# A change to a kernel

A Trainium2 kernel in raw Bass. Each change is traced through the code before it is run; then its result is given, and at the end why.

## The inputs

From the reference program:

~~~python
kernel_name = 'mk_seq_postln_d2_jaxref_r8_1ad02a'
~~~

The reference program's inputs, by name, type and shape:

~~~text
L0_attn_x: float32 [4, 512, 256]
L0_attn_Wq: float32 [256, 256]
L0_attn_Wk: float32 [256, 256]
L0_attn_Wv: float32 [256, 256]
L0_attn_Wo: float32 [256, 256]
L0_attn_Wb: float32 [256, 16]
L0_ffn_amp_w: float32 [256, 256]
L0_ffn_amp_b: float32 [256]
L0_ffn_ph_w: float32 [256, 256]
L0_ffn_ph_b: float32 [256]
L0_ffn_ent_w: float32 [2, 256, 1024]
L0_ffn_ent_b: float32 [2, 1024]
L0_ffn_ent_pw: float32 [2, 1024, 256]
L0_ffn_ent_pb: float32 [2, 256]
L0_ffn_path_w: float32 [2, 2, 256, 256]
L0_ffn_path_b: float32 [2, 2, 256]
L0_ffn_phase: float32 [2, 2, 256]
L0_ffn_ln3_g: float32 [2, 256]
L0_ffn_ln3_b: float32 [2, 256]
L0_ffn_ln4_g: float32 [2, 256]
L0_ffn_ln4_b: float32 [2, 256]
L1_attn_c_attn_w: float32 [288, 256]
L1_attn_c_attn_b: float32 [288]
L1_attn_c_proj_w: float32 [256, 256]
L1_attn_c_proj_b: float32 [256]
L1_ffn_Wg: float32 [256, 8]
L1_ffn_W: float32 [8, 256, 256]
L1_ffn_b: float32 [8, 256]
~~~

## The kernel

This version passes the check below. Parts that the changes do not touch are left out, as marked.

~~~python
from contextlib import ExitStack
import numpy as np
import concourse.bass as bass
from concourse import mybir
ALU = mybir.AluOpType
ACT = mybir.ActivationFunctionType
AX = mybir.AxisListType
F32 = mybir.dt.float32
BF16 = mybir.dt.bfloat16
P = 128
B, N, D, H = 4, 512, 256, 16
HD = D // H
KD = D // P
R = 32
NT = N // R
G4 = 4
NG = NT // G4
HG = H // 4
CH = 16
EPS_L2, EPS_LN = 1e-6, 1e-5
SCALE = HD ** -0.5
SLOT = 32
NGRP = B * HG
E = 8
PI = float(np.pi)
class Ctx:
    pass
def semaphores(nc, ctx, prefix):
    held = []
    ctx.callback(lambda: (nc.clear_and_free_semaphores(held), nc.all_engine_barrier()))
    def sem(name):
        held.append(nc.alloc_semaphore(prefix + name))
        return held[-1]
    return sem
def bcast(ap, dims):
    return bass.AP(tensor=ap.tensor, offset=ap.offset, ap=[list(ap.ap[0])] + [list(d) for d in dims])
def rows_bcast(dram, offset, n):
    return bass.AP(tensor=dram.tensor, offset=dram.offset + offset, ap=[[0, P], [1, n]])
def phase_qkv(nc, g):
    with ExitStack() as ctx:
        sb = lambda n, s, d=F32: ctx.enter_context(nc.sbuf_tensor(n, s, d))
        sem = semaphores(nc, ctx, "")
        WC = 3 * D + H
        w = sb("l0_wqkvb", [P, KD, WC])
        xT = sb("l0_xT", [P, G4, KD, P])
        qk = g.QKR
        t1 = sb("rope_t1", [P, G4, 2 * D])
        t2 = sb("rope_t2", [P, G4, 2 * D])
        qp = sb("q_slot_rows", [P, G4, H, 32])
        QKT = [g.rows32k[:, 8 * 2 * D:].rearrange("p (x b i) -> p x b i", x=8, b=B), sb("q_kb_T", [P, 8, B, P])]
        cosT, sinT = sb("rope_cos", [P, NT, HD]), sb("rope_sin", [P, NT, HD])
        ss = sb("k_sumsq", [P, G4, H])
        ld_x, ld_w, ld_c = sem("x_loaded"), sem("w_loaded"), sem("consts_loaded")
        xT_ps, xT_sb = sem("xT_in_psum"), sem("xT_in_sbuf")
        qk_ps, v_ps, qk_sb, v_sb = sem("qk_in_psum"), sem("v_in_psum"), sem("qk_in_sbuf"), sem("v_in_sbuf")
        bexp, beta_ok = sem("beta_exp"), sem("beta_steps")
        pad_ok, cos_ok, sin_ok, rot_ok = sem("pads_filled"), sem("cos_product"), sem("sin_product"), sem("rotated")
        sq_ok, ss_ok, rs_ok, kn_ok, kb_ok, kr_ok = (sem("k_squared"), sem("k_sums"), sem("k_rsqrt"), sem("kn_rows"), sem("kb_slot_rows"), sem("k_rows"))
        heads_st = g.heads_st
        op_ps, kk_sb, qt_sb = sem("operandT_psum"), sem("kT_and_kbT_sbuf"), sem("qT_sbuf")
# ... lines 61 to 66 stand in the diff
                sp.dma_start(g.X[R * b:R * b + R, :, :], x_d[b].rearrange("(c i) d -> i c d", i=R)).then_inc(ld_x, 16)
            sp.dma_start(g.idf[:, :], g.ident_d).then_inc(ld_c, 16)
# ... lines 69 to 81 stand in the diff
                act.dma_start(w[:, :, j * D:(j + 1) * D], wd.rearrange("(k p) n -> p k n", p=P)).then_inc(ld_w, 16)
            act.dma_start(w[:, :, 3 * D:], g.Wb.rearrange("(k p) n -> p k n", p=P)).then_inc(ld_w, 16)
            def transposed(c):
                act.wait_ge(xT_ps, c + 1)
                if c >= G4:
                    act.wait_ge(v_ps, c - G4 + 1)
                nc.scalar.copy(xT[:, c % G4, :, :], ps[:, c % 2, 0:KD * P].rearrange("p (k m) -> p k m", k=KD)).then_inc(xT_sb, 1)
            def rows(c):
                act.wait_ge(qk_ps, c + 1)
                if c >= 8 and c % G4 == 0:
                    act.wait_ge(kn_ok, c // G4 - 1)
                nc.scalar.copy(qk[:, c % 8, :], ps[:, 2 + c % 2, :]).then_inc(qk_sb, 1)
            def operands(c):
                q, o = c // G4, c % G4 * R
                act.wait_ge(op_ps, 2 * c + 2)
                nc.scalar.copy(g.KT[:, :, c, :], ps[:, 6, :].rearrange("p (g m) -> p g m", g=HG)).then_inc(kk_sb, 1)
                if q >= 2 and c % G4 == 0:
                    act.wait_ge(heads_st[q % 2], 16 * 5 * (q // 2))
                nc.scalar.copy(QKT[q % 2][:, 4:8, :, o:o + R], ps[:, 6, :].rearrange("p (x b i) -> p x b i", x=4, b=B)).then_inc(kk_sb, 1)
            for q in range(NG + 1):
                for j in range(G4):
                    if q < NG:
                        transposed(q * G4 + j)
                        rows(q * G4 + j)
                if q < NG:
                    act.wait_ge(v_sb, (q + 1) * G4)
                    gs = slice(q * G4, (q + 1) * G4)
                    nc.scalar.activation(g.beta[:, gs, :], g.beta[:, gs, :], ACT.Exp, scale=-1.0).then_inc(bexp, 1)
                if q >= 1:
                    for j in range(G4):
                        operands((q - 1) * G4 + j)
                if q >= 1:
                    act.wait_ge(kn_ok, q)
                    nc.scalar.copy(g.VK[:, (q - 1) * G4:q * G4, :, HD:2 * HD], g.KBP[:, (q - 1) * G4:q * G4, :, 0:HD]).then_inc(kr_ok, 1)
                if q < NG:
# ... lines 117 to 122 stand in the diff
            nc.vector.memset(g.eps[:, 1:2], EPS_L2).then_inc(pad_ok, 1)
            nc.vector.memset(qp[:, :, :, :], 0.0).then_inc(pad_ok, 1)
            def evac(c):
                dve.wait_ge(v_ps, c + 1)
                nc.vector.tensor_copy(g.VK[:, c, :, 0:HD], ps[:, 4 + c % 2, 0:D].rearrange("p (h e) -> p h e", h=H))
                nc.vector.tensor_copy(g.beta[:, c, :], ps[:, 4 + c % 2, D:D + H]).then_inc(v_sb, 1)
            def group(q):
                gs = slice(q * G4, (q + 1) * G4)
                rs = slice(q % 2 * G4, q % 2 * G4 + G4)
                be = g.beta[:, gs, :]
                dve.wait_ge(bexp, q + 1)
                nc.vector.tensor_scalar(be, be, 0.5, 0.5, ALU.mult, ALU.add).then_inc(beta_ok, 1)
                dve.wait_ge(qk_sb, (q + 1) * G4)
                if q == 0:
                    dve.wait_ge(ld_c, 48)
                else:
                    dve.wait_ge(rot_ok, 2 * q)
                t1v = t1[:, :, :].rearrange("p c (h e) -> p c h e", e=HD)
                qv = qk[:, rs, :].rearrange("p c (h e) -> p c h e", e=HD)
                cv = bcast(cosT[:, gs, :], [[HD, G4], [0, 2 * H], [1, HD]])
                nc.vector.tensor_tensor(t1v, qv, cv, ALU.mult).then_inc(cos_ok, 1)
                dve.wait_ge(beta_ok, 2 * q + 1)
                nc.vector.reciprocal(be, be).then_inc(beta_ok, 1)
                dve.wait_ge(sq_ok, q + 1)
                if q:
                    dve.wait_ge(kn_ok, q)
                nc.vector.tensor_reduce(ss[:, :, :], t2[:, :, D:].rearrange("p c (h e) -> p c h e", e=HD), AX.X, ALU.add).then_inc(ss_ok, 1)
                dve.wait_ge(sin_ok, 4 * (q + 1))
                dve.wait_ge(cos_ok, q + 1)
                nc.vector.tensor_tensor(qk[:, rs, D:], t1[:, :, D:], t2[:, :, D:], ALU.add).then_inc(rot_ok, 1)
                dve.wait_ge(rs_ok, 2 * q + 1)
                nc.vector.reciprocal(ss[:, :, :], ss[:, :, :]).then_inc(rs_ok, 1)
                dve.wait_ge(pad_ok, 3)
                if q:
                    dve.wait_ge(op_ps, 2 * q * G4 - 1)
                nc.vector.tensor_tensor(qp[:, :, :, HD:2 * HD], t1v[:, :, 0:H, :], t2[:, :, 0:D].rearrange("p c (h e) -> p c h e", e=HD), ALU.add).then_inc(rot_ok, 1)
            def q_operands(c):
                q, o = c // G4, c % G4 * R
                dve.wait_ge(op_ps, 2 * c + 1)
                if q >= 2 and c % G4 == 0:
                    dve.wait_ge(heads_st[q % 2], 16 * 5 * (q // 2))
                nc.vector.tensor_copy(QKT[q % 2][:, 0:4, :, o:o + R], ps[:, 7, :].rearrange("p (x b i) -> p x b i", x=4, b=B)).then_inc(qt_sb, 1)
            for q in range(NG + 1):
                if q < NG:
                    for j in range(G4):
                        evac(q * G4 + j)
                if q >= 1:
                    for j in range(G4):
                        q_operands((q - 1) * G4 + j)
                if q < NG:
                    group(q)
        @block.gpsimd
        def _(pool):
            def group(q):
                gs = slice(q * G4, (q + 1) * G4)
                rs = slice(q % 2 * G4, q % 2 * G4 + G4)
                qv = qk[:, rs, :].rearrange("p c (h e) -> p c h e", e=HD)
                t2v = t2[:, :, :].rearrange("p c (h e) -> p c h e", e=HD)
                pool.wait_ge(qk_sb, (q + 1) * G4)
                if q:
                    pool.wait_ge(rot_ok, 2 * q)
                nc.gpsimd.tensor_tensor(t2[:, :, D:], qk[:, rs, D:], qk[:, rs, D:], ALU.mult).then_inc(sq_ok, 1)
                for h in (0, H):
                    if h:
                        pool.wait_ge(ss_ok, q + 1)
                    for lo, hi in ((0, 8), (8, 0)):
                        sv = bcast(sinT[:, gs, lo:lo + 8], [[HD, G4], [0, H], [1, 8]])
                        nc.gpsimd.tensor_tensor(t2v[:, :, h:h + H, lo:lo + 8], qv[:, :, h:h + H, hi:hi + 8], sv, ALU.mult).then_inc(sin_ok, 1)
                pool.wait_ge(rs_ok, 2 * q + 2)
                pool.wait_ge(rot_ok, 2 * q + 1)
                kv = qk[:, rs, D:].rearrange("p c (h e) -> p c h e", e=HD)
                nc.gpsimd.tensor_tensor(g.KBP[:, gs, :, 0:HD], kv, bcast(ss[:, :, :], [[H, G4], [1, H], [0, HD]]), ALU.mult).then_inc(kn_ok, 1)
                pool.wait_ge(kn_ok, q + 1)
                pool.wait_ge(beta_ok, 2 * q + 2)
                nc.gpsimd.tensor_tensor(g.KBP[:, gs, :, HD:2 * HD], g.KBP[:, gs, :, 0:HD], bcast(g.beta[:, gs, :], [[H, G4], [1, H], [0, HD]]), ALU.mult).then_inc(kb_ok, 1)
            pool.wait_ge(ld_c, 48)
            for q in range(NG):
                group(q)
        @block.tensor
        def _(pe):
# ... lines 203 to 210 left out
            def project(c):
# ... lines 212 to 220 left out
                for k in range(KD):
                    last = nc.tensor.matmul(ps[:, 4 + c % 2, 0:D + H], xT[:, c % G4, k, :], w[:, k, 2 * D:], start=(k == 0), stop=(k == KD - 1))
                last.then_inc(v_ps, 1)
            def operands(c):
                q, j = c // G4, c % G4
                def heads(n, src):
                    for x in range(HG):
                        last = nc.tensor.transpose(ps[:, 6 + n % 2, x * P:(x + 1) * P], src[:, 4 * x:4 * x + 4, :].rearrange("p h e -> p (h e)"), g.idf[:, :])
# ... lines 229 to 234 left out
                if c >= 1:
                    pe.wait_ge(kk_sb, 2 * c)
# ... lines 237 to 245 left out
            for j in range(G4):
                operands((NG - 1) * G4 + j)
def phase_delta(nc, g):
# ... lines 249 to 251 left out
    with ExitStack() as both:
        sb = lambda n, s, d=F32: both.enter_context(nc.sbuf_tensor(n, s, d))
        VA = sb("v_new", [P, NV, H, 2 * HD])
        IS = sb("eye_and_state", [P, 2, B, 2, 2, HD])
        eye, minus, half = sb("slot_eye", [P, 2 * HD]), sb("slot_minus_one", [P, 2]), sb("half_rows", [P, 2])
        delta_blocks(nc, g, ps, UW, VA, IS, eye, minus, half)
        delta_scan(nc, g, ps, UW, VA, IS, minus, half, NV, NB2)
def delta_blocks(nc, g, ps, UW, VA, IS, eye, minus, half):
    with ExitStack() as ctx:
        sb = lambda n, s, d=F32: ctx.enter_context(nc.sbuf_tensor(n, s, d))
        sem = semaphores(nc, ctx, "")
        AT = g.AT
        L = sb("block_A", [P, CH, H, CH])
        T = sb("block_inv", [P, CH, H, CH])
        tmp = sb("update", [P, 64 * CH])
        bl, bh = sb("block_beta", [P, CH, H]), sb("block_beta_by_slot", [P, CH, H])
        ND, NQ = 3, NT // 4
        TD = [t.rearrange("p (c x h i) -> p c x h i", c=2, x=2 * B, h=H) for t in (g.rows32k[:, 0:2 * P * H], g.rows32k[:, 2 * P * H:4 * P * H],
                                                                                  L[:, :, :, :].rearrange("p j h i -> p (j h i)"))]
        gram_ps, l_ok, bl_ok, bh_ok, la_ok, t_init, t_step = (sem("gram_psum"), sem("block_A_loaded"), sem("block_beta_loaded"), sem("block_beta_sorted"),
# ... lines 272 to 274 left out
        ld, start_ok = sem("chain_consts_loaded"), sem("chain_start")
        td_zero, td_ld, uw_ps = sem("inv_diagonals_zeroed"), [sem(f"inv_diagonal_loaded{i}") for i in range(ND)], sem("uw_psum")
        block = ctx.enter_context(nc.Block())
        def diagonal(copy, c, b):
            r = slice(R * b, R * b + R)
            src = ps[r, 4 * (c % 2):4 * (c % 2) + 4, :].rearrange("p j (q m) -> p j q m", q=HG)[:, :, :, R * b:R * b + R].rearrange("p j q (f m) -> p j q f m", f=2)
            return copy(AT[r, c, :, :, :, :].rearrange("p f j q m -> p j q f m"), src)
        def uw_rows(copy, c):
            return copy(UW[:, :, c, :], ps[:, c % 4, :].rearrange("p (q m) -> p q m", q=HG))
        def load_blocks(eng, q, hf):
            eng.wait_ge(gram_st[q], 16)
            for b in range(B):
                p0 = 2 * NT * b + 8 * q + hf
                src = bass.AP(tensor=g.gram_d.tensor, offset=((R * b + CH * hf) * NT + 4 * q) * 2 * CH * H + hf * CH * H,
                              ap=[[2 * CH * H, 4], [NT * 2 * CH * H, CH], [1, CH * H]])
                eng.dma_start(L[p0:p0 + 7:2, :, :, :].rearrange("p j h i -> p j (h i)"), src).then_inc(l_ok, 16)
        def load_inverse(eng, n, hf):
            if n < ND:
                eng.wait_ge(td_zero, 1 if n < 2 else 2)
            else:
                eng.wait_ge(uw_ps, 2 * (n - ND) + 2)
            eng.wait_ge(inv_st, 16)
            for b in range(B):
                r0, p0 = R * b + CH * hf, 2 * NT * b + 4 * n + hf
                src = bass.AP(tensor=g.inv_d.tensor, offset=p0 * CH * CH * H, ap=[[CH * H, CH], [2 * CH * CH * H, 2], [1, CH * H]])
                eng.dma_start(TD[n % ND][r0:r0 + CH, :, 2 * b + hf, :, :].rearrange("p c h i -> p c (h i)"), src).then_inc(td_ld[n % ND], 16)
        @block.tensor
        def _(pe):
            for c in range(NT):
# ... lines 304 to 306 left out
                for gq in range(HG):
                    for j in range(4):
                        kt = g.KT[SLOT * j:SLOT * j + HD, gq, c, :]
                        last = nc.tensor.matmul(ps[:, 4 * (c % 2) + j, gq * P:(gq + 1) * P], kt, kt, start=True, stop=True)
                last.then_inc(gram_ps, 1)
            for i in range(2):
                pe.wait_ge(at_ok[i], 2 * NT)
            for c in range(NT):
                n = c // 2
                if c % 2 == 0:
                    pe.wait_ge(td_ld[n % ND], 16 * 8 * (n // ND + 1))
                if c >= 4:
                    pe.wait_ge(uw_ok[c % 2], c // 2 - 1)
                for gq in range(HG):
                    for j in range(4):
                        last = nc.tensor.matmul(ps[SLOT * j:SLOT * j + SLOT, c % 4, gq * P:(gq + 1) * P], g.VK[:, c, 4 * gq + j, :],
                                                TD[n % ND][:, c % 2, :, HG * j + gq, :], start=True, stop=True)
                last.then_inc(uw_ps, 1)
        @block.vector
        def _(dve):
            dve.wait_ge(g.heads_st[0], 16 * 5 * NG // 2)
            for c in range(NT):
                dve.wait_ge(gram_ps, c + 1)
                for b in range(2):
                    diagonal(nc.vector.tensor_copy, c, b).then_inc(at_ok[0], 1)
            dve.wait_ge(l_ok, 16 * 2 * B * NQ)
            dve.wait_ge(bh_ok, 1)
            for j in range(0, CH, 4):
                lj = L[:, j:j + 4, :, j + 1:].rearrange("p j h i -> p (j h) i")
                nc.vector.tensor_tensor(lj, lj, bcast(bh[:, j:j + 4, :], [[1, 4 * H], [0, CH - 1 - j]]), ALU.mult).then_inc(la_ok, 1)
            dve.wait_ge(t_init, CH + 1)
            for j in range(CH - 1):
                n_m, n_i = j + 1, CH - 1 - j
                t = bcast(tmp[:, :], [[H * n_i, n_m], [n_i, H], [1, n_i]])
                a = bcast(L[:, j, :, j + 1:], [[0, n_m], [CH, H], [1, n_i]])
                tj = bcast(T[:, 0:1, :, j:j + 1], [[H * CH, n_m], [CH, H], [0, n_i]])
                ti = T[:, 0:n_m, :, j + 1:]
                if j == 0:
                    dve.wait_ge(la_ok, CH // 4)
                if j:
                    dve.wait_ge(t_step, 2 * j)
                nc.vector.tensor_tensor(t, a, tj, ALU.mult).then_inc(t_step, 1)
                dve.wait_ge(t_step, 2 * j + 1)
                nc.vector.tensor_tensor(ti, ti, t, ALU.subtract).then_inc(t_step, 1)
            for c in range(0, NT, 2):
                dve.wait_ge(uw_ps, c + 1)
                uw_rows(nc.vector.tensor_copy, c).then_inc(uw_ok[0], 1)
        @block.scalar
        def _(act):
            act.wait_ge(g.heads_st[0], 16 * 5 * NG // 2)
            for c in range(NT):
                act.wait_ge(gram_ps, c + 1)
                for b in range(2, B):
                    diagonal(nc.scalar.copy, c, b).then_inc(at_ok[1], 1)
                if c % 4 == 3 and c > 3:
                    load_blocks(act, c // 4 - 1, 1)
            load_blocks(act, NQ - 1, 1)
            for n in range(ND):
                load_inverse(act, n, 1)
            for c in range(1, NT, 2):
                act.wait_ge(uw_ps, c + 1)
                uw_rows(nc.scalar.copy, c).then_inc(uw_ok[1], 1)
                if c // 2 + ND < NT // 2:
                    load_inverse(act, c // 2 + ND, 1)
        @block.gpsimd
        def _(pool):
            for i in range(2):
                pool.wait_ge(g.heads_st[i], 16 * 5 * NG // 2)
            nc.gpsimd.memset(T[:, :, :, :], 0.0).then_inc(t_init, 1)
            pool.wait_ge(t_init, 1)
            for m in range(CH):
                nc.gpsimd.memset(T[:, m, :, m], 1.0).then_inc(t_init, 1)
            pool.wait_ge(bl_ok, 16 * 2 * B)
            nc.gpsimd.tensor_copy(bh[:, :, :].rearrange("p i (j q) -> p i j q", j=4), bl[:, :, :].rearrange("p i (q j) -> p i j q", j=4)).then_inc(bh_ok, 1)
            nc.gpsimd.memset(VA[:, :, :, :], 1.0).then_inc(start_ok, 1)
            pool.wait_ge(ld, 48)
            for f in range(2):
                for q in range(2):
                    nc.gpsimd.tensor_copy(IS[:, f, :, :, q, :], bcast(eye[:, :], [[0, B], [HD, 2], [1, HD]])).then_inc(start_ok, 1)
            pool.wait_ge(l_ok, 16 * 2 * B * NQ)
            nc.gpsimd.memset(g.rows32k[:, :], 0.0).then_inc(td_zero, 1)
            pool.wait_ge(t_step, 2 * (CH - 1))
# ... lines 389 to 409 stand in the diff
            for n in range(NT // 2):
                load_inverse(sp, n, 0)
            sp.wait_ge(ld, 48)
def delta_scan(nc, g, ps, UW, VA, IS, minus, half, NV, NB2):
    with ExitStack() as ctx:
        sem = semaphores(nc, ctx, "")
        mask_ld, ones_ok = sem("mask_loaded"), sem("ones_rows")
        g.maskq = g.forever.enter_context(nc.sbuf_tensor("mask_q_rows", [P, N], F32, side="right"))
        g.QS, g.KS = (g.ring.enter_context(nc.sbuf_tensor(n, [P, g.NS, HG, N], F32, side="right")) for n in ("q_heads", "kb_heads"))
        is_ok, vn_ps, vn_ok, su_ps = ([sem(f"{n}{f}") for f in range(2)] for n in ("eye_and_state", "v_new_psum", "v_new_rows", "state_psum"))
        va_out = [sem(f"v_new_stored{i}") for i in range(NV)]
        block = ctx.enter_context(nc.Block())
        VO = 2 * 2 * HD
        @block.tensor
        def _(pe):
            for s in range(NB2):
                c = s // 2
                for f in range(2):
                    if s:
                        pe.wait_ge(is_ok[f], 2 * s)
                    for q in range(2):
                        for x in range(2):
                            for b in range(B):
                                last = nc.tensor.matmul(ps[R * b:R * b + R, 4 * f + x, VO + 2 * HD * q:VO + 2 * HD * (q + 1)],
                                                        UW[64 * x:64 * x + 64, 2 * f + q, c, R * b:R * b + R], IS[64 * x:64 * x + 64, f, b, :, q, :], start=True, stop=True)
                    last.then_inc(vn_ps[f], 1)
                if s + 1 < NB2:
                    for f in range(2):
                        pe.wait_ge(vn_ok[f], s + 1)
                        for q in range(2):
                            for x in range(2):
                                h0 = 4 * (2 * f + q) + 2 * x
                                for b in range(B):
                                    last = nc.tensor.matmul(ps[64 * x:64 * x + 64, 4 * f + b, 0:VO].rearrange("p (j q e) -> p j q e", j=2, q=2)[:, :, q, :],
                                                            g.KBP[R * b:R * b + R, c, h0:h0 + 2, :].rearrange("p h e -> p (h e)"), VA[R * b:R * b + R, s % NV, h0:h0 + 2, 0:HD],
                                                            start=True, stop=True)
                        last.then_inc(su_ps[f], 1)
        @block.vector
        def _(dve):
            for s in range(1, NB2):
                for f in range(2):
                    if s > 1:
                        dve.wait_ge(is_ok[f], 2 * s - 2)
                    dve.wait_ge(su_ps[f], s)
                    for j in range(2):
                        st = IS[:, f, :, j, :, :].rearrange("p b q e -> p b (q e)")
                        nc.vector.scalar_tensor_tensor(out=st, in0=ps[:, 4 * f:4 * f + 4, 2 * HD * j:2 * HD * (j + 1)], scalar=minus[:, j:j + 1], in1=st,
                                                       op0=ALU.mult, op1=ALU.add).then_inc(is_ok[f], 1)
        @block.scalar
        def _(act):
            for s in range(NB2):
                for f in range(2):
                    act.wait_ge(vn_ps[f], s + 1)
                    if s >= NV:
                        act.wait_ge(va_out[s % NV], 16 * B * (s // NV))
                    nc.scalar.activation(VA[:, s % NV, 8 * f:8 * f + 8, 0:HD].rearrange("p (q x j) e -> p q x j e", q=2, x=2),
                                         ps[:, 4 * f:4 * f + 2, VO:2 * VO].rearrange("p x (q j e) -> p q x j e", q=2, j=2), ACT.Copy,
                                         scale=half[:, s % 2:s % 2 + 1]).then_inc(vn_ok[f], 1)
        @block.gpsimd
        def _(pool):
            nc.gpsimd.memset(g.KS[:, :, :, :], 1.0).then_inc(ones_ok, 1)
            for i in range(2):
                pool.wait_ge(g.heads_st[i], 16 * 5 * NG // 2)
            pool.wait_ge(ones_ok, 1)
            for b in range(g.NS):
                pool.wait_ge(vn_ok[1], (25, NB2 - 1, NB2)[b])
                load_heads(pool, g, b)
        @block.sync
        def _(sp):
            sp.dma_start(g.maskq[:, :], g.maskq_d).then_inc(mask_ld, 16)
            for s in range(NB2):
                c, hf = s // 2, s % 2
                for f in range(2):
                    sp.wait_ge(vn_ok[f], s + 1)
                for b in range(B):
                    i0, r0 = R * (c % 4) + CH * hf, R * b + CH * hf
                    sp.dma_start(g.VN[i0:i0 + CH, b, c // 4, :], VA[r0:r0 + CH, s % NV, :, :].rearrange("p h e -> p (h e)")).then_inc(va_out[s % NV], 16)
            for i in range(NV):
                sp.wait_ge(va_out[i], 16 * B * len(range(i, NB2, NV)))
            sp.wait_ge(mask_ld, 16)
# ... lines 490 to 505 left out
def load_heads(eng, g, b):
    s = b % g.NS
    for x, dst, r0, n in [(0, g.QS, 0, P)] + [(1, g.KS, SLOT * j + HD, HD) for j in range(4)]:
        eng.dma_start(dst[r0:r0 + n, s, :, :], g.heads_d[x, r0:r0 + n].rearrange("p (x b n) -> p x b n", x=HG, b=B)[:, :, b, :]).then_inc(g.heads_ld[b], 16)
def phase_attention(nc, g, name, OT, QT, KT, streamed, max_row, va):
    with ExitStack() as ctx:
        sb = lambda n, s, d=F32: ctx.enter_context(nc.sbuf_tensor(f"{name}_{n}", s, d))
# ... lines 513 to 527 left out
        def _(sp):
            if streamed:
                for b in range(g.NS, B):
                    sp.wait_ge(e_ps, 2 * UNITS * HG * (b - g.NS + 1))
                    load_heads(sp, g, b)
        @block.tensor
        def _(pe):
            def scoresT(G, u, i, part):
                b, gq, j = G // HG, G % HG, 2 * (u % 2) + i
# ... lines 537 to 545 left out
                r = slice(SLOT * j, SLOT * j + SLOT)
# ... lines 547 to 549 left out
            def rows(G, u, i, part):
                b, gq, j = G // HG, G % HG, 2 * (u % 2) + i
# ... lines 552 to 558 left out
                r = slice(SLOT * j, SLOT * j + SLOT)
# ... lines 560 to 567 left out
            def pv(G, kb, o):
                b, gq = G // HG, G % HG
# ... lines 570 to 574 left out
                for j in range(4):
                    last = nc.tensor.matmul(ps[SLOT * j:SLOT * j + SLOT, PV_BANK, kb * P:N], va(b, kb, 4 * gq + j), PT[:, G % 2, j, o:o + w], start=(kb == 0), stop=(kb == 3))
# ... lines 577 to 596 left out
        def _(dve):
            nc.vector.memset(mx[:, :, :, :], 0.0).then_inc(zero_ok, 1)
            dve.wait_ge(zero_ok, 1)
            for n, (G, u) in enumerate(ROW_ORDER):
                b, gq = G // HG, G % HG
                dve.wait_ge(row_ps, n + 1)
                if u < UNITS:
                    h0 = 2 * (u % 2)
                    for t, o in ROWS[u]:
                        w = (t + 1) * P
                        for i in range(2):
                            out = mx[:, G % 2, t, SLOT * (h0 + i) + max_row:SLOT * (h0 + i) + max_row + 1]
# ... lines 609 to 616 left out
        def _(act):
            def out_group(G):
                b, gq = G // HG, G % HG
                act.wait_ge(pv_ok, G + 1)
                nc.scalar.copy(OT[:, gq, :, R * b:R * b + R], ps[:, PV_BANK, :].rearrange("p (c i) -> p c i", c=NT)).then_inc(ot_sb, 1)
# ... lines 622 to 642 left out
class LayerNorm:
    def __init__(self, nc, ctx, name, eps):
        self.nc = nc
        sb = lambda n, s: ctx.enter_context(nc.sbuf_tensor(f"{name}_{n}", s, F32))
# ... lines 647 to 680 left out
def phase_out_proj(nc, g, name, OT, load_w, bias):
    with ExitStack() as ctx:
        sb = lambda n, s, d=F32: ctx.enter_context(nc.sbuf_tensor(f"{name}_{n}", s, d))
        sem = semaphores(nc, ctx, f"{name}_")
        ps = g.ps
        rec = sb("inv_sum", [P, 2, H])
        on = sb("heads", [P, 2, D])
# ... lines 688 to 698 left out
        def _(pe):
            def rows(c):
                if c >= 2:
                    pe.wait_ge(on_ok, c - 1)
                for q in range(HG):
# ... lines 704 to 730 left out
        def _(dve):
            def heads(c):
# ... lines 733 to 735 left out
                v = ps[:, c % 2, :].rearrange("p (h e) -> p h e", h=H)
                nc.vector.reciprocal(rec[:, c % 2, :], v[:, :, HD]).then_inc(rec_ok, 1)
                dve.wait_ge(rec_ok, c + 1)
                nc.vector.tensor_tensor(on[:, c % 2, :].rearrange("p (h e) -> p h e", h=H), v[:, :, 0:HD],
                                        bcast(rec[:, c % 2, :], [[1, H], [0, HD]]), ALU.mult).then_inc(on_ok, 1)
# ... lines 741 to 775 left out
def alloc_ffn_weights(nc, g, ctx):
    F4 = 4 * D
    sb = lambda n, s: ctx.enter_context(nc.sbuf_tensor(f"wt_{n}", s, F32))
# ... lines 779 to 799 left out
def phase_weights(nc, g):
    F4 = 4 * D
    KF = F4 // P
    with ExitStack() as ctx:
        sb = lambda n, s, d=F32: ctx.enter_context(nc.sbuf_tensor(f"wt_{n}", s, d))
# ... lines 805 to 808 left out
        ld, ldp = g.ffn_ld, g.phase_ld
# ... lines 810 to 816 left out
        def _(dve):
            p0, p1 = ph[:, 0, :], ph[:, 1, :]
# ... lines 819 to 825 left out
            step(nc.vector.tensor_scalar(kk[:, :], p0, 1.0 / (2 * PI), None, ALU.mult))
# ... lines 827 to 831 left out
            for cc in (c1, c2, c3):
                step(nc.vector.scalar_tensor_tensor(out=p0, in0=kk[:, :], scalar=-cc, in1=p0, op0=ALU.mult, op1=ALU.add))
            step(nc.vector.tensor_scalar(p0, p0, 3.1415925, -3.1415925, ALU.min, ALU.max))
            step(nc.vector.scalar_tensor_tensor(out=p1, in0=p0, scalar=-1.0, in1=p0, op0=ALU.mult, op1=ALU.min))
            step(nc.vector.tensor_scalar(p1, p1, PI / 2, None, ALU.add))
            dve.wait_ge(sin_ok, 1)
            step(nc.vector.tensor_tensor(p0, p0, p1, ALU.add))
            dve.wait_ge(ld, 16 * NLD)
            for l in range(2):
                mod = [p0[:, (2 * l + q) * D:(2 * l + q + 1) * D] for q in range(2)]
# ... lines 842 to 844 left out
            step(nc.vector.tensor_tensor(pb[:, :], pb[:, :], p0, ALU.mult))
# ... lines 846 to 864 left out
        def _(pe):
            pe.wait_ge(ld, 16 * NLD)
# ... lines 867 to 887 left out
def phase_ffn(nc, g):
    with ExitStack() as ctx:
        sb = lambda n, s, d=F32: ctx.enter_context(nc.sbuf_tensor(f"ffn_{n}", s, d))
# ... lines 891 to 907 left out
        def _(pe):
            def xpose(n):
                if n >= 2:
                    pe.wait_ge(t_sb, n - 1)
                if n < NT:
                    src = g.X[:, n, :]
                elif n < 2 * NT:
                    pe.wait_ge(h0_ok, 2 * ((n - NT) // G4 + 1))
                    src = Hh[:, n - NT, :]
                else:
                    pe.wait_ge(h_ok, n - 2 * NT + 1)
                    src = Hh[:, n % NT, :]
                for k in range(KD):
                    last = nc.tensor.transpose(ps[:, n % 2, k * P:(k + 1) * P], src[:, k * P:(k + 1) * P], g.idf[:, :])
# ... lines 922 to 945 left out
        def _(act):
# ... lines 947 to 958 left out
            for q in range(NG):
# ... lines 960 to 964 left out
            for q in range(NG):
# ... lines 966 to 980 left out
        def _(dve):
# ... lines 982 to 985 left out
            for q in range(NG):
# ... lines 987 to 1024 left out
        def _(pool):
            for q in range(NG):
# ... lines 1027 to 1053 left out
def load_l1_qkv(sp, g):
# ... lines 1055 to 1063 left out
    for j in range(4):
        for x in range(HG + 1):
            o = HD * (4 * x + j) if x < HG else D
            sp.dma_start(g.qk_bias[SLOT * j:SLOT * j + HD, x:x + 1], bass.AP(tensor=cb.tensor, offset=o, ap=[[1, HD], [1, 1]])).then_inc(g.l1_ld, 16)
    sp.dma_start(g.v_bias[:, :], rows_bcast(cb, D + HD, HD)).then_inc(g.l1_ld, 16)
    sp.dma_start(g.cpb[:, :], rows_bcast(d["L1_attn_c_proj_b"], 0, D)).then_inc(g.l1_ld, 16)
L1_LOADS = 5 + 4 * (HG + 1) + 2
def phase_l1_qkv(nc, g):
    with ExitStack() as ctx:
        sb = lambda n, s, d=F32: ctx.enter_context(nc.sbuf_tensor(f"l1q_{n}", s, d))
# ... lines 1074 to 1076 left out
        wq, wv = sb("c_attn_slotsT", [P, KD, HG + 1, 4, SLOT]), sb("c_attn_vT", [P, KD, HD])
        xT = sb("xT", [P, KD, B, N])
        ld = g.l1_ld
# ... lines 1080 to 1082 left out
        NU = (HG + 1) * B
        @block.tensor
        def _(pe):
            pe.wait_ge(ld, 16 * L1_LOADS)
            for j in range(5):
# ... lines 1088 to 1090 left out
                for k in range(KD):
                    src = ca[0:n, j, k * P:(k + 1) * P] if j < 3 else cp[:, j - 3, k * P:(k + 1) * P]
                    last = nc.tensor.transpose(ps[:, j % 2, k * P:k * P + n], src, g.idf[0:n, 0:n])
# ... lines 1094 to 1102 left out
            for b in range(B):
# ... lines 1104 to 1108 left out
            for u in range(NU):
                b, x = u // (HG + 1), u % (HG + 1)
# ... lines 1111 to 1116 left out
        def _(act):
            act.wait_ge(pad_ok, 1)
            for j in range(5):
                act.wait_ge(w_ps, j + 1)
                src = ps[:, j % 2, 0:KD * P].rearrange("p (k m) -> p k m", k=KD)
                if j < 2:
                    nc.scalar.copy(wq[:, :, 2 * j:2 * j + 2, :, 0:HD].rearrange("p k x j e -> p k (x j) e"), src.rearrange("p k (h e) -> p k h e", e=HD)).then_inc(w_sb, 1)
                elif j == 2:
                    nc.scalar.copy(wq[:, :, HG, :, 0:HD], bass.AP(tensor=src.tensor, offset=src.offset, ap=[list(src.ap[0]), [P, KD], [0, 4], [1, HD]]))
                    nc.scalar.copy(wv[:, :, :], src[:, :, HD:2 * HD]).then_inc(w_sb, 2)
                else:
                    nc.scalar.copy(g.cpT[:, :, (j - 3) * P:(j - 2) * P], src).then_inc(w_sb, 1)
            for c in range(NT):
                act.wait_ge(t_ps, c + 1)
                nc.scalar.copy(xT[:, :, :, c * R:(c + 1) * R], ps[:, 2 + c % 2, 0:KD * P].rearrange("p (k b i) -> p k b i", k=KD, b=B)).then_inc(t_sb, 1)
            for u in range(NU):
                b, x = u // (HG + 1), u % (HG + 1)
                act.wait_ge(q_ps, u + 1)
                dst = g.QT1[:, x, b, :] if x < HG else g.KT1[:, b, :]
# ... lines 1136 to 1143 left out
def phase_moe(nc, g):
    with ExitStack() as ctx:
        sb = lambda n, s, d=F32: ctx.enter_context(nc.sbuf_tensor(f"moe_{n}", s, d))
# ... lines 1147 to 1153 left out
        order = sb("order", [P, E])
# ... lines 1155 to 1166 left out
        def _(sp):
            for c in range(NT):
                sp.wait_ge(ln.y_ok, c + 1)
                for b in range(B):
                    sp.dma_start(g.out[b, c * R:(c + 1) * R, :], g.X[R * b:R * b + R, c, :]).then_inc(st, 16)
            sp.wait_ge(st, 16 * B * NT)
        @block.tensor
        def _(pe):
# ... lines 1175 to 1205 left out
            for q in range(NG):
# ... lines 1207 to 1211 left out
            pe.wait_ge(ct_sb, NG)
# ... lines 1213 to 1217 left out
        def _(act):
# ... lines 1219 to 1223 left out
            for q in range(NG):
# ... lines 1225 to 1280 left out
def program(nc, g, upto=99):
    with ExitStack() as ctx:
        sb = lambda n, s, d=F32: ctx.enter_context(nc.sbuf_tensor(n, s, d))
# ... lines 1284 to 1290 left out
        g.heads_st = [ctx.enter_context(nc.semaphore(f"heads_stored{i}")) for i in range(2)]
        g.beta_st = ctx.enter_context(nc.semaphore("beta_stored"))
        g.heads_ld = [ctx.enter_context(nc.semaphore(f"heads_loaded{i}")) for i in range(B)]
        g.ring = ExitStack()
        rows32k = g.rows32k = sb("rows_32k", [P, NT * 2 * D])
        g.QKR = rows32k[:, :].rearrange("p (c n) -> p c n", c=NT)
        g.AT = rows32k[:, :].rearrange("p (c f j q m) -> p c f j q m", c=NT, f=2, j=4, q=HG)
        g.VN = rows32k[:, :].rearrange("p (b k n) -> p b k n", b=B, k=4)
        with ExitStack() as c2:
            sb2 = lambda n, s, d=F32: c2.enter_context(nc.sbuf_tensor(n, s, d))
            g.VK = sb2("v_and_k_rows", [P, NT, H, 2 * HD])
            g.KBP = sb2("kb_slot_rows", [P, NT, H, SLOT])
            g.KT = sb2("kT", [P, HG, NT, P])
            g.beta = sb2("beta", [P, NT, H])
# ... lines 1305 to 1311 left out
        g.qk_bias, g.v_bias = sb("qk_bias", [P, HG + 1]), sb("v_bias", [P, HD])
        g.l1_ld, g.ffn_ld, g.phase_ld = (ctx.enter_context(nc.semaphore(n)) for n in ("l1_params_loaded", "ffn_params_loaded", "ffn_phase_loaded"))
        with ExitStack() as c2:
            OT = c2.enter_context(nc.sbuf_tensor("l0_heads_out", [P, HG, NT, P], F32))
# ... lines 1316 to 1340 left out
        with ExitStack() as c2:
            sb2 = lambda n, s, d=F32: c2.enter_context(nc.sbuf_tensor(n, s, d))
            OT = sb2("l1_heads_out", [P, HG, NT, P])
            g.cpT, g.VA1 = sb2("c_projT", [P, KD, D]), sb2("v1_rows", [P, B * 4, 2 * HD])
            with ExitStack() as c3:
                g.QT1 = c3.enter_context(nc.sbuf_tensor("l1_q_heads", [P, HG, B, N], F32, side="right"))
                g.KT1 = c3.enter_context(nc.sbuf_tensor("l1_k_heads", [P, B, N], F32, side="right"))
# ... lines 1348 to 1361 left out
def consts():
    low = np.float32(-3e38)
    q, k = np.arange(P)[:, None], np.arange(P)[None, :]
    slot, slot_head = np.arange(P)[:, None] % SLOT, np.arange(P)[:, None] // SLOT
# ... lines 1366 to 1369 left out
    lay = lambda a: np.ascontiguousarray(np.tile(a.reshape(NT, R, HD).transpose(1, 0, 2), (B, 1, 1)), dtype=np.float32)
    return {
        "ident": np.eye(P, dtype=np.float32),
        "maskq": np.concatenate([np.zeros((P, N - P), np.float32), np.where(k > q, low, np.float32(0))], 1),
        "chain": np.concatenate([np.where((slot < HD) & (slot_head % 2 == head) & (slot == col), 1, 0), np.where((slot_head % 2 == np.arange(2)[None, :]) & (slot >= HD), -1, 0),
                                 np.arange(P)[:, None] % R // CH == np.arange(2)[None, :]], 1).astype(np.float32),
        "ones": np.ones((1, N), np.float32),
        "slot_one": np.tile((np.arange(P)[:, None] % SLOT == HD) & (np.arange(HG + 1)[None, :] == HG), 1).astype(np.float32),
# ... lines 1378 to 1383 left out
def build(nc, arrays, upto=99):
# ... lines 1385 to 1388 left out
    g.ident_d, g.maskq_d, g.slot_one_d, g.chain_d, g.ones_d, g.cos_d, g.sin_d = (d[n] for n in ("ident", "maskq", "slot_one", "chain", "ones", "cos", "sin"))
    g.out = nc.dram_tensor("out_0_dram", (B, N, D), F32, kind="ExternalOutput").ap()
    scratch = lambda n, s, t: nc.dram_tensor(n, s, t, kind="Internal").ap()
    g.heads_d = scratch("heads_scratch", (2, P, HG * B * N), F32)
    g.gram_d, g.inv_d = scratch("gram_scratch", (P, NT, 2 * CH * H), F32), scratch("inverse_scratch", (P, CH * H * CH), F32)
    g.beta_d = scratch("beta_scratch", (P, NT * H), F32)
# ... lines 1395 to 1404 left out
~~~

## The check

Each version is built for the chip and then run in the instruction-level simulator with its race detector on. The run must end, and the outputs must be finite and agree with the reference within bounds. A version can fail by a data race, a semaphore race, a deadlock, NaN or inf, wrong values, a read of memory that it has not written, or a refusal by the build. The simulator fills memory that was never written with NaN and refuses most reads of bytes that still belong to an earlier tile.

## Change 1, to the kernel above

~~~diff
--- before.py
+++ after.py
@@ -61,6 +61,9 @@
         ps = g.ps
         x_d = g.x_in
         block = ctx.enter_context(nc.Block())
+        def store_heads(eng, q, x, r0, n):
+            eng.dma_start(g.heads_d[x, r0:r0 + n].rearrange("p (x b n) -> p (x b) n", x=HG, b=B)[:, :, q * P:(q + 1) * P],
+                          QKT[q % 2][r0:r0 + n, 4 * x:4 * x + 4, :, :].rearrange("p x b n -> p (x b) n")).then_inc(heads_st[q % 2], 16)
         @block.sync
         def _(sp):
             for b in range(B):
@@ -69,13 +72,14 @@
             sp.dma_start(cosT[:, :, :], g.cos_d).then_inc(ld_c, 16)
             sp.dma_start(sinT[:, :, :], g.sin_d).then_inc(ld_c, 16)
             for q in range(NG):
+                if q == NG - 1:
+                    sp.wait_ge(beta_ok, 2 * NG)
+                    sp.dma_start(g.beta_d, g.beta[:, :, :].rearrange("p c h -> p (c h)")).then_inc(g.beta_st, 16)
                 sp.wait_ge(qt_sb, G4 * (q + 1))
+                store_heads(sp, q, 0, 0, P)
                 sp.wait_ge(kk_sb, 2 * G4 * (q + 1))
-                for x, r0, n in [(0, 0, P)] + [(1, SLOT * j + HD, HD) for j in range(4)]:
-                    sp.dma_start(g.heads_d[x, r0:r0 + n].rearrange("p (x b n) -> p (x b) n", x=HG, b=B)[:, :, q * P:(q + 1) * P],
-                                 QKT[q % 2][r0:r0 + n, 4 * x:4 * x + 4, :, :].rearrange("p x b n -> p (x b) n")).then_inc(heads_st[q % 2], 16)
-            sp.wait_ge(beta_ok, 2 * NG)
-            sp.dma_start(g.beta_d, g.beta[:, :, :].rearrange("p c h -> p (c h)")).then_inc(g.beta_st, 16)
+                for j in range(4 if q < NG - 1 else 2):
+                    store_heads(sp, q, 1, SLOT * j + HD, HD)
         @block.scalar
         def _(act):
             for j, wd in enumerate((g.Wq, g.Wk, g.Wv)):
@@ -117,6 +121,9 @@
                     act.wait_ge(ss_ok, q + 1)
                     act.wait_ge(pad_ok, 3)
                     nc.scalar.activation(ss[:, :, :], ss[:, :, :], ACT.Sqrt, bias=g.eps[:, 1:2]).then_inc(rs_ok, 1)
+            act.wait_ge(kk_sb, 2 * G4 * NG)
+            for j in (2, 3):
+                store_heads(act, NG - 1, 1, SLOT * j + HD, HD)
         @block.vector
         def _(dve):
             nc.vector.memset(g.eps[:, 0:1], EPS_LN).then_inc(pad_ok, 1)
@@ -389,21 +396,26 @@
             nc.gpsimd.memset(L[:, :, :, :], 0.0).then_inc(td_zero, 1)
         @block.sync
         def _(sp):
-            sp.wait_ge(g.beta_st, 16)
-            for b in range(B):
-                for hf in range(2):
-                    src = bass.AP(tensor=g.beta_d.tensor, offset=(R * b + CH * hf) * NT * H, ap=[[H, NT], [NT * H, CH], [1, H]])
-                    p0 = 2 * NT * b + hf
-                    sp.dma_start(bl[p0:p0 + 2 * NT - 1:2, :, :], src).then_inc(bl_ok, 16)
-            sp.dma_start(eye[:, :], g.chain_d[:, 0:2 * HD]).then_inc(ld, 16)
-            sp.dma_start(minus[:, :], g.chain_d[:, 2 * HD:2 * HD + 2]).then_inc(ld, 16)
-            sp.dma_start(half[:, :], g.chain_d[:, 2 * HD + 2:2 * HD + 4]).then_inc(ld, 16)
+            def load_consts(sp):
+                for i in range(2):
+                    sp.wait_ge(g.heads_st[i], 16 * 5 * NG // 2)
+                sp.wait_ge(g.beta_st, 16)
+                for b in range(B):
+                    for hf in range(2):
+                        src = bass.AP(tensor=g.beta_d.tensor, offset=(R * b + CH * hf) * NT * H, ap=[[H, NT], [NT * H, CH], [1, H]])
+                        p0 = 2 * NT * b + hf
+                        sp.dma_start(bl[p0:p0 + 2 * NT - 1:2, :, :], src).then_inc(bl_ok, 16)
+                sp.dma_start(eye[:, :], g.chain_d[:, 0:2 * HD]).then_inc(ld, 16)
+                sp.dma_start(minus[:, :], g.chain_d[:, 2 * HD:2 * HD + 2]).then_inc(ld, 16)
+                sp.dma_start(half[:, :], g.chain_d[:, 2 * HD + 2:2 * HD + 4]).then_inc(ld, 16)
             for q in range(NQ):
                 for i in range(2):
                     sp.wait_ge(at_ok[i], 8 * (q + 1))
                 sp.dma_start(g.gram_d[:, 4 * q:4 * q + 4, :], AT[:, 4 * q:4 * q + 4, :, :, :, :].rearrange("p c f j q m -> p c (f j q m)")).then_inc(gram_st[q], 16)
                 if q:
                     load_blocks(sp, q - 1, 0)
+                else:
+                    load_consts(sp)
             load_blocks(sp, NQ - 1, 0)
             sp.wait_ge(t_step, 2 * (CH - 1))
             sp.dma_start(g.inv_d[:, :], T[:, :, :, :].rearrange("p m h i -> p (m h i)")).then_inc(inv_st, 16)
~~~

### Trace

1. The diff, hunk by hunk.
- `phase_qkv`: new helper `store_heads(eng, q, x, r0, n)`. It reads `QKT[q % 2]`, writes `g.heads_d`, and increments `heads_st[q % 2]` by 16.
- `phase_qkv` sync: the beta store moves ahead of the q = 3 stores. The Q store no longer waits for `kk_sb`. At q = 3 only j = 0, 1 are stored here.
- `phase_qkv` scalar: after its loop it waits `kk_sb` ≥ 32, then stores j = 2, 3 of q = 3.
- `delta_blocks` sync: the beta and constant loads move into `load_consts`, run after the first gram store, with new waits on both `heads_st`. `bl`, `eye`, `minus` and `half` are touched.

2. Helper legality. NG = 16/4 = 4. The source is `QKT[..][r0:r0+n, 4*x:4*x+4]`, rows from dim 0, and the destination is DRAM. Both expressions equal the removed ones. `heads_st` and `QKT` are defined before use, and `act` already issues DMAs for `w`. No new operand form appears.

3. Counts.
- `heads_st[0]`: q = 0 gives 1 + 4 stores and q = 2 gives 1 + 4, so 10·16 = 160.
- `heads_st[1]`: q = 1 gives 5. At q = 3 sync gives 1 + 2 and scalar gives 2, so the total is again 160.
- The waits ask `16 * 5 * NG // 2` = 160. Rows for j = 0..3 are each stored once.

4. Does the Q store read unfinished data? It reads `QKT[q%2][:, 0:4]`, written only by `q_operands`, which increments `qt_sb` once per c. At q = 0 the wait is 4, at q = 2 it is 12, at q = 3 it is 16. The K half `4:8` is written by the scalar engine with `kk_sb`, two increments per c, and is read only after `kk_sb` ≥ 8(q+1). On scalar, `act.wait_ge(kk_sb, 2 * G4 * NG)` is a wait for 32, the full count, so its DMA follows the copies. Closed.

5. Can an early Q store's increment satisfy a reuse wait meant for older stores? The reuse waits are `heads_st[q % 2]` ≥ 80 at c = 8 and c = 12, on both vector and scalar.
- The q = 2 Q store needs `qt_sb` ≥ 12. Vector has by then passed its own wait for 80 at c = 8, and only the five q = 0 stores can have made that 80.
- Scalar's wait at c = 8 could stand later than that store only if `operands(8)` were late. `qt_sb` 12 needs `op_ps` ≥ 2·11+1 = 23, and PE at c = 10 waits `kk_sb` ≥ 20, which scalar gives only after `operands(9)`. So scalar's wait is also past.
- At q = 3 the same chain gives c = 12 and `heads_st[1]`. The two scalar stores follow scalar's own wait for 80 and all of `kk_sb`, whose c = 15 part follows PE work later than vector's c = 12 wait by `qt_sb` order. The transposes' exact waits are partly left out, but 80 is already complete before any of these increments. Closed.

6. Beta store. Sync at q = 3 waits `beta_ok` ≥ 8. Vector's `group(3)` adds the seventh and eighth, the eighth on `reciprocal(be, be)`. Does `group(3)` need a q = 3 store? Before it vector runs `q_operands(8..11)`, whose 80 on `heads_st[0]` comes from q = 0 stores already issued. `q_operands(12)` wants 80 on `heads_st[1]`, from q = 1 stores, also issued. There is no cycle. `g.beta` has no later writer in the printed lines, and its final write is in the count waited on.

7. Phase end. The stores may still be in flight when `phase_qkv` frees `q_kb_T`, which is QKT[1]. The Trainium skill's DMA page says issue order on a queue is not completion order, and `heads_st[1]` ≥ 160 protects those bytes. `heads_st` and `beta_st` are held by `program`, outside the cleared `held` list. Which delta tensors fall on `q_kb_T`?

8. Layout of the left stack from the phase base, in bytes per partition. In `phase_qkv`: `w` 6272, `xT` 4096, `t1` 8192, `t2` 8192, `qp` 8192, so `q_kb_T` runs from 34944 to 51328. In delta: `VA` NV·2048, `IS` 2048, `eye`/`minus`/`half` 144, `L` 16384, `T` 16384, `tmp` 4096, `bl` and `bh` 1024 each. The definitions of NV and UW are left out. A bound comes from `delta_scan`: rows32k, VK, KBP and KT take 131072; QS and KS with three slots (the tuple of three) 49152; maskq 2048; `g.X` 16384. That is 198656 of about 212992, so a further 32768 for UW cannot fit beside them (its indexing matches `g.KT`). With about 14 KiB left, less `IS`, beta and small tensors, NV is at most about 5. Then `L` ends near 28816, below 34944. `T`, `tmp`, `bl` and `bh` can overlap `q_kb_T`.

9. Each overlapping writer.
- `T`: pool waits both `heads_st[i]` for 160 before its memset. Vector writes T after `t_init`.
- `bl`: `load_consts` now waits both `heads_st[i]`, then `beta_st`, before its loads.
- `bh`: pool, after `bl_ok`.
- `tmp`: vector, after `t_init` and `l_ok`.
- `L` by scalar: `load_blocks(act, 0, 1)` waits only `gram_st[0]`, and the first gram store now precedes the `heads_st[1]` wait. By step 8, `L` lies below `q_kb_T`, over `xT`, `t1` and `t2`, used only by compute engines before the barrier. It would matter only if NV were 8 or more.
- `AT` in rows32k covers QKT[0]. Vector and scalar both wait `heads_st[0]` ≥ 160, and q = 3 does not use QKT[0].

10. Deadlock in delta? The first gram store needs `at_ok[i]` ≥ 8, from vector and scalar copies that wait on PE and `heads_st[0]`. None needs `bl` or the constants. `load_consts` then waits only on stores already issued in the previous phase. Pool waits `bl_ok` ≥ 128 (8 loads) and `ld` ≥ 48 (3 loads), both reached. Sync goes on to q = 1 and `load_blocks(sp, 0, 0)`. Vector's `l_ok` ≥ 16·2·4·4 = 512 is still fed by both queues. Pool's `IS` fill and T memset do not block sync before `load_consts`. Closed.

11. First reads under the moved order. `bl` is read by pool after `bl_ok`, `eye` after `ld` ≥ 48. `minus` and `half` are used in the next phase, after sync's final `sp.wait_ge(ld, 48)`. `heads_d` is read after both 160 waits, which include the scalar stores.

12. Weighing. Totals agree, no wait cycle exists, and the early Q store waits on its true producer. The riskiest new access is the late scalar-queue store from `q_kb_T` while delta reuses that memory. It is closed by `sp.wait_ge(g.heads_st[i], 16 * 5 * NG // 2)` in `load_consts` and by pool's equal waits. The residual doubt is the unseen placement of `L`. The forecast is a pass.

Verdict before the run: it passes the check (chance of passing: 88 in 100).

### Result

The version passed the check. It also gave the right result on a Trainium2 chip.

## Why change 1 passed

A near version failed with a data race:

~~~text
RaceCondition: Single-core race (core 0)
WRITE(block_beta) without proper synchronization with prior op READ(q_kb_T) that updates heads_stored1 to 112, but this WRITE only waited on heads_stored1 >= 80. Both are SDMA packets (numbered per (queue, engine) ring, over the whole run, in the order their producers registered them): prior is packets on HWDGE queue of SP (qSPDynamicHW) engines 0,1,2,3,4,5,6,7,8,9,10,11,12,13,14,15 (#24 on engine 0); current is packets on HWDGE queue of SP (qSPDynamicHW) engines 0,1,2,3,4,5,6,7,8,9,10,11,12,13,14,15 (#26 on engine 0): the two DMAs spray these bytes over their engines differently (or the simul [cut]
[cut]
~~~

From that version to this one:

~~~diff
--- before.py
+++ after.py
@@ -397,13 +397,16 @@
         @block.sync
         def _(sp):
-            sp.wait_ge(g.beta_st, 16)
-            for b in range(B):
-                for hf in range(2):
-                    src = bass.AP(tensor=g.beta_d.tensor, offset=(R * b + CH * hf) * NT * H, ap=[[H, NT], [NT * H, CH], [1, H]])
-                    p0 = 2 * NT * b + hf
-                    sp.dma_start(bl[p0:p0 + 2 * NT - 1:2, :, :], src).then_inc(bl_ok, 16)
-            sp.dma_start(eye[:, :], g.chain_d[:, 0:2 * HD]).then_inc(ld, 16)
-            sp.dma_start(minus[:, :], g.chain_d[:, 2 * HD:2 * HD + 2]).then_inc(ld, 16)
-            sp.dma_start(half[:, :], g.chain_d[:, 2 * HD + 2:2 * HD + 4]).then_inc(ld, 16)
+            def load_consts(sp):
+                for i in range(2):
+                    sp.wait_ge(g.heads_st[i], 16 * 5 * NG // 2)
+                sp.wait_ge(g.beta_st, 16)
+                for b in range(B):
+                    for hf in range(2):
+                        src = bass.AP(tensor=g.beta_d.tensor, offset=(R * b + CH * hf) * NT * H, ap=[[H, NT], [NT * H, CH], [1, H]])
+                        p0 = 2 * NT * b + hf
+                        sp.dma_start(bl[p0:p0 + 2 * NT - 1:2, :, :], src).then_inc(bl_ok, 16)
+                sp.dma_start(eye[:, :], g.chain_d[:, 0:2 * HD]).then_inc(ld, 16)
+                sp.dma_start(minus[:, :], g.chain_d[:, 2 * HD:2 * HD + 2]).then_inc(ld, 16)
+                sp.dma_start(half[:, :], g.chain_d[:, 2 * HD + 2:2 * HD + 4]).then_inc(ld, 16)
             for q in range(NQ):
                 for i in range(2):
@@ -412,4 +415,6 @@
                 if q:
                     load_blocks(sp, q - 1, 0)
+                else:
+                    load_consts(sp)
             load_blocks(sp, NQ - 1, 0)
             sp.wait_ge(t_step, 2 * (CH - 1))
~~~

The easiest place to break was the reuse of `q_kb_T`. Its q = 3 stores can still be reading when `delta_blocks` loads `bl` into overlapping bytes. The beta store now precedes those stores, so `g.beta_st` ≥ 16 says nothing about them.

In `load_consts` the line `sp.wait_ge(g.heads_st[i], 16 * 5 * NG // 2)` asks for 160 on both semaphores. `heads_st[1]` reaches 160 only after ten stores, five at q = 1 and five at q = 3, including the two from scalar.

The near version has only the `beta_st` wait. Its message names WRITE(block_beta) against READ(q_kb_T), which updates `heads_stored1` to 112, with only 80 waited on. Since 80 + 2·16 = 112, the prior read is likely the j = 0 store of q = 3.

Before the change the beta store came last on the sync queue. What protected `bl` there was likely that its increment on each engine follows the earlier stores. The Trainium skill's DMA page calls that increment strongly ordered, per SDMA engine.

The rule comes from the message and that page: a reuse whose DMA sprays the bytes differently, and which no later store's increment on the queue covers, waits for the full count of the earlier DMA. Calling `load_consts` after the first gram store closes no cycle, since that store needs neither `bl` nor the constants.

The trace in hindsight. The forecast was right. Step 7 decided it by asking which delta tensors fall on `q_kb_T`, and step 9 closed it with both waits for 160. Recounted: 160 per semaphore, `q_kb_T` from 34944 to 51328, 198656 before UW, and `L` reaching it only from NV = 8.

Step 8 rested on left-out definitions of NV and UW and on three slots; step 5 partly on left-out transpose waits. The near message confirms the overlap of `block_beta` with `q_kb_T`. The pass settles for the simulator the doubt about `L`.

To carry over. When a store is moved ahead of other stores on its queue, check every later wait on its semaphore: reuse of the memory those other stores read is then not covered by that wait, and a wait for their own full count covers it.
